# A change to a kernel

A Trainium2 kernel in raw Bass for eight cores. Each change is traced through the code before it is run; then its result is given, and at the end why.

## The inputs

The reference program's inputs, by name, type and shape, before any split over the cores:

~~~text
x: float32 [1, 2048, 256]
ctx_768: float32 [1, 1601, 192]
g_xattn: float32 [1]
g_ffn: float32 [1]
L0_xattn_Wq: float32 [256, 256]
L0_xattn_bq: float32 [256]
L0_xattn_Wk: float32 [192, 256]
L0_xattn_bk: float32 [256]
L0_xattn_Wv: float32 [192, 256]
L0_xattn_bv: float32 [256]
L0_xattn_Wo: float32 [256, 256]
L0_xattn_bo: float32 [256]
L0_ffn_router_W: float32 [2, 256, 6]
L0_ffn_router_b: float32 [2, 6]
L0_ffn_gate_bias: float32 [2, 6]
L0_ffn_exp_Wup: float32 [6, 256, 256]
L0_ffn_exp_bup: float32 [6, 256]
L0_ffn_exp_Wg: float32 [6, 256, 256]
L0_ffn_exp_bg: float32 [6, 256]
L0_ffn_exp_Wdown: float32 [6, 256, 256]
L0_ffn_exp_bdown: float32 [6, 256]
L0_ffn_share_Wup: float32 [256, 512]
L0_ffn_share_bup: float32 [512]
L0_ffn_share_Wg: float32 [256, 256]
L0_ffn_share_bg: float32 [256]
L0_ffn_share_Wdown: float32 [256, 256]
L0_ffn_share_bdown: float32 [256]
L0_ffn_norm_w: float32 [2, 256]
~~~

## The kernel

This version passes the check below. Parts that the changes do not touch are left out, as marked.

~~~python
from contextlib import ExitStack
import numpy as np
import concourse.bass as bass
from concourse import mybir
F32 = mybir.dt.float32
F32R = mybir.dt.float32r
ALU = mybir.AluOpType
ACT = mybir.ActivationFunctionType
AX = mybir.AxisListType
CORES = 8
P = 128
D = 256
C = D // P
NTOK = 2048
TOK = NTOK // CORES
TILES = TOK // P
DC = 192
DR = DC - P
KEYS = 1601
KPAD = KEYS + 1
KB = (KEYS + P - 1) // P
YN_HALF = (range(0, 7), range(7, KB))
SW = KEYS // 4
SB = [(0, SW), (SW, 2 * SW), (2 * SW, 3 * SW), (3 * SW, KPAD)]
TGRP = [range(0, 2), range(2, 6), range(6, 10), range(10, KB)]
NE = 6
ROUNDS = 2
UNITS = 2 + NE
SHARED = (1, 2)
DOWNS = UNITS - 1
DCOUNT = DOWNS - 1 + TILES
SCALE = 1.0 / float(np.sqrt(D // 8))
LN_EPS = 1e-5
RMS_EPS = 1e-6
A, B, E, A_LO = 0, 1, 2, 3
Y, YB, Y_LO, YE = 0, 1, 2, 3
PASSES = ((A, Y), (A_LO, Y), (A, Y_LO), (B, YB), (E, YE))
ONE_HI, ONE_LO = 64, 96
HI, LO = 0, 1
SUM_COL = DC
WQ = 0
WK = WQ + C * D
WV = WK + C * 3 * P
WO = WV + C * D
WA = WO + C * D
WARM = 2 * P
ATT_PARTS = (slice(WQ, WK), slice(WK, WV), slice(WV, WO), slice(WO, WA))
MAT = C * D
WMATS = [3, 4] + [3] * (NE - 1)
WSETS = len(WMATS)
LATE_SETS = (5, 6)
SPLIT_ORDER = [(0, 0), (1, 0), (0, 1), (1, 1), (1, 2), (2, 0), (3, 0), (2, 1), (0, 2), (4, 0), (3, 1), (1, 3),
               (5, 0), (4, 1), (2, 2), (6, 0), (5, 1), (3, 2), (6, 1), (4, 2), (5, 2), (6, 2)]
BEFORE_NORM = 6
BQ = 0
BU = BQ + C
BG = BU + C * UNITS
NCOL = BG + C * UNITS
R_RB = 0
R_GB = R_RB + NE * ROUNDS
R_G = R_GB + NE * ROUNDS
NROW = R_G + 2
W_HI, W_LO, W_HI2 = 0, 32, 64
TWO_HI, TWO_LO = 31, 96
LN_BANKS, Q_BANKS, Z_BANKS, VO_BANK = (0, 3), (1, 2), (0, 3, 1), 7
SCORE = ((4, 5, 6, 7), (0, 1, 2, 3))
U_BANK, UT_BANK, OUT_BANK = (4, 7), 5, (6, 4)
H_BANKS, G_BANKS, D_BANKS, R_BANK = (0, 1, 2), (3, 4), (5, 6), 7
XS_BANKS = (D_BANKS[0], G_BANKS[1])
WARM_START, WARM_GAP, WARM_NORM = 20, 3, 16
def weight_set(k):
    return k if k < SHARED[1] else k - 1
def up_mat(k):
    return 1 if k == SHARED[1] else 0
def gate_mat(k):
    return 2 if k in SHARED else 1
def down_mat(k):
    return 3 if k in SHARED else 2
def down_index(r, k):
    return DOWNS * r + (0 if k == 0 else k - 1)
def expert(k):
    return 0 if k == 0 else k - len(SHARED)
def late_unit(k):
    return 0 if k == 3 else k - 2
def wait(eng, sem, value):
    if value > 0:
        eng.wait_ge(sem, value)
def build(nc, x, ctxT, ctx, w_att, b_o, w_ffn, cols, rows, w_router, b_down, norm_rows, out):
    with ExitStack() as stack:
        place = [(nc.sbuf_base + 31) // 32 * 32]
        def at(name, shape, dt, offset):
            return nc.alloc_sbuf_tensor_at(name, shape, dt, offset=offset)
        def sb(name, shape, dt=F32):
            size = 4 * int(np.prod(shape[1:]))
            t = at(name, shape, dt, place[0])
            place[0] += (size + 31) // 32 * 32
            return t
        def sem(name):
            return stack.enter_context(nc.semaphore(name))
# ... lines 100 to 104 left out
        tri = sb("tri", [P, NE, NE])
        tanh_g = sb("tanh_g", [P, 2])
# ... lines 107 to 114 left out
        rsum = sb("rsum", [P, TILES])
        rsum2 = sb("rsum2", [P, TILES])
        rinv = sb("rinv", [P, TILES])
        scale_out = sb("scale_out", [P, TILES])
        bmax = sb("bmax", [P, TILES, 4])
        rmax = sb("rmax", [P, TILES])
        negm = sb("negm", [P, TILES])
        bn6 = sb("bn6", [P, 2, TILES, 6])
        mv = sb("mv", [P, 2, TILES, 2])
        var = sb("var", [P, 2, TILES])
        rstd = sb("rstd", [P, 2, TILES])
        sums = sb("sums", [P, TILES])
        root = sb("root", [P, TILES])
        rt_g = sb("rt_g", [P, TILES, NE])
        rt_b = sb("rt_b", [P, TILES, NE])
        rt_gt = sb("rt_gt", [P, TILES, NE, NE])
        rt_eq = sb("rt_eq", [P, TILES, NE, NE])
        rt_c = sb("rt_c", [P, TILES, NE])
        rt_s = sb("rt_s", [P, TILES])
        rt_w = sb("rt_w", [P, TILES, NE])
        rt_n = sb("rt_n", [P, TILES, NE])
        rt_wf = sb("rt_wf", [P, TILES, NE])
        x_in = sb("x_in", [P, TILES, D])
        u_low = at("u_low", [P, TILES, D], F32, place[0])
        x2 = sb("x2", [P, TILES, D])
        state = sb("state", [P, TILES, D])
        wa_hi = sb("wa_hi", [P, WA], F32R)
        wa_raw = at("wa_raw", [P, WA], F32, place[0])
        wa_lo = sb("wa_lo", [P, WA], F32R)
        bo_rows = sb("bo_rows", [P, C * D])
# ... lines 145 to 159 left out
        def place_set(s):
            w_hi[s] = sb(f"w_hi{s}", [P, WMATS[s] * MAT], F32R)
            w_raw[s] = at(f"w_raw{s}", [P, WMATS[s] * MAT], F32, place[0])
            w_lo[s] = sb(f"w_lo{s}", [P, WMATS[s] * MAT], F32R)
# ... lines 164 to 184 left out
        as0 = sb("as0", [P, C, TOK])
        a_hi = sb("a_hi", [P, 3, C, TOK], F32R)
        a_lo = sb("a_lo", [P, 3, C, TOK], F32R)
        acc = sb("acc", [P, TILES, D + 1])
        sq = sb("sq", [P, TILES, D + 1])
        wT = sb("wT", [P, TOK], F32R)
        assert place[0] <= end, (place[0], end)
        assert end <= nc.sbuf_usable_end, (end, nc.sbuf_usable_end)
        ps = stack.enter_context(nc.psum_tensor("ps", [P, 8, 512], F32))
        ld_cols, ld_rows, ld_norm, ld_bo, ld_small = (sem(n) for n in (
            "ld_cols", "ld_rows", "ld_norm", "ld_bo", "ld_small"))
        ld_x = [sem(f"ld_x{t}") for t in range(TILES)]
        ld_wa = [sem(f"ld_wa{n}") for n in range(len(ATT_PARTS))]
        ld_y = [sem(f"ld_y{b}") for b in range(len(SB))]
        ld_yn = [sem(f"ld_yn{h}") for h in range(2)]
        ld_w = [sem(f"ld_w{s}") for s in range(WSETS)]
        out_done = sem("out_done")
        zeroed, ident_done, warm_done, pads_done, tri_done, half_done, one_rows, twos, small_hi, small_lo = (sem(n) for n in (
            "zeroed", "ident_done", "warm_done", "pads_done", "tri_done", "half_done", "one_rows", "twos", "small_hi", "small_lo"))
# ... lines 204 to 207 left out
        w_split_hi = [sem(f"w_split_hi{s}") for s in range(WSETS)]
        w_split_lo = [sem(f"w_split_lo{s}") for s in range(WSETS)]
        tanh_done = sem("tanh_done")
        ln_st, ln_ag, ln_var, ln_rs, ln_done, lnT_mm, lnT_hi, lnT_lo = (sem(n) for n in (
            "ln_st", "ln_ag", "ln_var", "ln_rs", "ln_done", "lnT_mm", "lnT_hi", "lnT_lo"))
        q_mm, q_act, q_dve, z_mm, z_act, z_dve = (sem(n) for n in ("q_mm", "q_act", "q_dve", "z_mm", "z_act", "z_dve"))
        wvo_mm, wvo_sum, wvo_act, wvo_dve = (sem(n) for n in ("wvo_mm", "wvo_sum", "wvo_act", "wvo_dve"))
        s_mm, s_max, s_max4, s_neg, s_exp = (sem(n) for n in ("s_mm", "s_max", "s_max4", "s_neg", "s_exp"))
        t_mm, t_act, t_dve = (sem(n) for n in ("t_mm", "t_act", "t_dve"))
        sum_done, inv_done, gate_done, u_part, u_mm, u_dve, uT_mm, uT_act, uT_dve, o_mm, o_x2 = (sem(n) for n in (
            "sum_done", "inv_done", "gate_done", "u_part", "u_mm", "u_dve", "uT_mm", "uT_act", "uT_dve", "o_mm", "o_x2"))
        xT_mm, xs_act, xs_dve = (sem(n) for n in ("xT_mm", "xs_act", "xs_dve"))
        h_mm, h_act, h_dve, g_mm, g_act, a_mul, a_sum, a_act, a_dve, a_pool, d_mm = (sem(n) for n in (
            "h_mm", "h_act", "h_dve", "g_mm", "g_act", "a_mul", "a_sum", "a_act", "a_dve", "a_pool", "d_mm"))
        y_dve = [sem(f"y_dve{t}") for t in range(TILES)]
        r_mm, r_chain, r_tanh, r_sig, r_ready, wT_mm, wT_act = (sem(n) for n in (
            "r_mm", "r_chain", "r_tanh", "r_sig", "r_ready", "wT_mm", "wT_act"))
        eps_done, sq_act, ms_pool, y_norm, e_w, f_dve = (sem(n) for n in (
            "eps_done", "sq_act", "ms_pool", "y_norm", "e_w", "f_dve"))
        def f(ap):
            return ap.bitcast(F32)
        def mat(m):
            return slice(m * MAT, m * MAT + MAT)
        def yn_half(v, h):
            return v[:, YN_HALF[h][0]:YN_HALF[h][-1] + 1, :]
        def turned(t):
            return ps[:, XS_BANKS[t], 0:D].rearrange("p (c n) -> p c n", c=C)
        def down_place(r, k, t):
            if k == UNITS - 1:
                return (H_BANKS[(UNITS * r + k - 1) % 3], G_BANKS[0])[t], 0
            return D_BANKS[down_index(r, k) % 2], t * D
        block = stack.enter_context(nc.Block())
        @block.sync
        def _(sp):
            for t in range(TILES):
# ... lines 243 to 251 left out
            for h in range(2):
                sp.dma_start(yn_half(yn_raw[:, :, LO, :], h), yn_half(ctx, h)).then_inc(ld_yn[h], 16)
            sp.dma_start(rowp[:], rows.broadcast_to([P, NROW])).then_inc(ld_rows, 16)
            sp.dma_start(w_raw[0][:], w_ffn[:, 0:WMATS[0] * MAT]).then_inc(ld_w[0], 16)
            sp.dma_start(wr_raw[:], w_router).then_inc(ld_small, 16)
# ... lines 257 to 261 left out
            for s in range(1, WSETS):
                if s == LATE_SETS[0]:
                    sp.wait_ge(s_mm, TILES * len(SB))
                sp.dma_start(w_raw[s][:], w_ffn[:, first:first + WMATS[s] * MAT]).then_inc(ld_w[s], 16)
                first += WMATS[s] * MAT
                if s == 1:
                    sp.dma_start(w_rows[:], norm_rows.broadcast_to([P, ROUNDS * D])).then_inc(ld_norm, 16)
            ot = out.rearrange("(t p) d -> p t d", p=P)
            for t in range(TILES):
                sp.wait_ge(f_dve, t + 1)
                sp.dma_start(ot[:, t, :], x2[:, t, :]).then_inc(out_done, 16)
            sp.wait_ge(out_done, 16 * TILES)
        @block.gpsimd
        def _(pool):
# ... lines 276 to 288 left out
            def ln_root(n, t):
                pool.wait_ge(ln_var, TILES * n + t + 1)
                nc.gpsimd.tensor_tensor(rstd[:, n, t:t + 1], var[:, n, t:t + 1], half[:], ALU.pow).then_inc(ln_rs, 1)
            for t in range(TILES):
                ln_root(0, t)
# ... lines 294 to 327 left out
            def set_low(s, m):
                pool.wait_ge(w_split_hi[s], m + 1)
                nc.gpsimd.tensor_tensor(w_lo[s][:, mat(m)], w_raw[s][:, mat(m)], f(w_hi[s][:, mat(m)]),
                                        ALU.subtract).then_inc(w_split_lo[s], 1)
# ... lines 332 to 339 left out
            def norm_root(r, t):
                pool.wait_ge(sq_act, TILES * r + t + 1)
                nc.gpsimd.tensor_tensor(root[:, t:t + 1], sums[:, t:t + 1], half[:], ALU.pow).then_inc(ms_pool, 1)
# ... lines 343 to 351 left out
        def _(act):
            def weights_high(n):
                act.wait_ge(ld_wa[n], 16)
                nc.scalar.copy(wa_hi[:, ATT_PARTS[n]], wa_raw[:, ATT_PARTS[n]]).then_inc(wa_split_hi[n], 1)
            def context_high(b):
                lo, hi = SB[b]
                act.wait_ge(ld_y[b], 16)
                nc.scalar.copy(yk[:, Y:YB + 1, lo:hi], y_raw[:, :, lo:hi]).then_inc(y_hi, 1)
            def rows_high(h):
                act.wait_ge(ld_yn[h], 16)
                nc.scalar.copy(yn_half(yn[:, :, HI, :], h), yn_half(yn_raw[:, :, LO, :], h)).then_inc(yn_split_hi, 1)
            def set_high(s, m):
                act.wait_ge(ld_w[s], 16)
                nc.scalar.copy(w_hi[s][:, mat(m)], w_raw[s][:, mat(m)]).then_inc(w_split_hi[s], 1)
            weights_high(0)
            weights_high(2)
            weights_high(3)
            for c in range(C):
                act.wait_ge(lnT_mm, c + 1)
                nc.scalar.copy(xT_hi[:, c, :], ps[:, LN_BANKS[c], 0:TOK]).then_inc(lnT_hi, 1)
            weights_high(1)
            act.wait_ge(ld_cols, 16)
            for c in range(C):
                act.wait_ge(q_mm, c + 1)
                nc.scalar.activation(q_hi[:, c, :], ps[:, Q_BANKS[c], 0:TOK], ACT.Identity,
                                     bias=colp[:, BQ + c:BQ + c + 1]).then_inc(q_act, 1)
            context_high(0)
            context_high(1)
            for part in (A, B, E):
                act.wait_ge(z_mm, part + 1)
                nc.scalar.copy(zt[:, part, :], ps[:, Z_BANKS[part], 0:TOK]).then_inc(z_act, 1)
            context_high(2)
            context_high(3)
            rows_high(0)
            rows_high(1)
            act.wait_ge(ld_rows, 16)
            nc.scalar.activation(tanh_g[:], rowp[:, R_G:R_G + 2], ACT.Tanh).then_inc(tanh_done, 1)
            def exponent(t):
                act.wait_ge(s_neg, t + 1)
                first = SCORE[t][0]
                nc.scalar.activation(prob[t][:, 0:3 * SW].rearrange("p (b n) -> p b n", b=3), ps[:, first:first + 3, 0:SW],
                                     ACT.Exp, bias=negm[:, t:t + 1], scale=SCALE,
                                     accum_out=rsum[:, t:t + 1]).then_inc(s_exp, 1)
                nc.scalar.activation(prob[t][:, 3 * SW:KEYS], ps[:, first + 3, 0:KEYS - 3 * SW], ACT.Exp,
                                     bias=negm[:, t:t + 1], scale=SCALE,
                                     accum_out=rsum2[:, t:t + 1]).then_inc(s_exp, 1)
            def probs_high(t, i):
                n, k0 = len(TGRP[i]) * P, TGRP[i][0] * P
                act.wait_ge(t_mm, 4 * t + i + 1)
                nc.scalar.copy(pT_hi[t][:, k0:k0 + n], ps[:, SCORE[t][i], 0:n]).then_inc(t_act, 1)
            def values_high(t):
                act.wait_ge(uT_mm, t + 1)
                nc.scalar.copy(uT_hi[:, t], ps[:, UT_BANK, t * D:t * D + D].rearrange("p (c n) -> p c n", c=C)).then_inc(uT_act, 1)
            def sets_high(first, end):
                for s, m in SPLIT_ORDER[first:end]:
                    set_high(s, m)
            exponent(0)
            act.wait_ge(wvo_sum, 1)
            nc.scalar.copy(wvo_hi[:], vo[:].rearrange("p (c n) -> p c n", c=C)).then_inc(wvo_act, 1)
            for i in range(4):
                probs_high(0, i)
# ... lines 413 to 419 left out
            sets_high(2, 3)
            act.wait_ge(half_done, 1)
            nc.scalar.activation(warm[:], half[:], ACT.Silu)
            sets_high(3, 5)
            values_high(1)
            sets_high(5, 11)
            def input_high(r, t):
                act.wait_ge(xT_mm, TILES * r + t + 1)
                nc.scalar.copy(xT_hi[:, :, t * P:t * P + P], turned(t)).then_inc(xs_act, 1)
            def after_up(r, k):
                n = UNITS * r + k
                wait(act, g_mm, n - 1)
                act.wait_ge(h_mm, n + 1)
                for c in range(C):
                    nc.scalar.activation(h_hi[:, n % 2, c, :], ps[:, H_BANKS[n % 3], c * TOK:c * TOK + TOK], ACT.Identity,
                                         bias=colp[:, BU + C * k + c:BU + C * k + c + 1]).then_inc(h_act, 1)
            def after_gate(r, k):
                n = UNITS * r + k
                wait(act, a_mul, C * (n - 1))
                act.wait_ge(g_mm, n + 1)
                for c in range(C):
                    nc.scalar.activation(sg[:, n % 2, c, :], ps[:, G_BANKS[n % 2], c * TOK:c * TOK + TOK], ACT.Silu,
                                         bias=colp[:, BG + C * k + c:BG + C * k + c + 1]).then_inc(g_act, 1)
            def activated_high(r, k):
                n, m = UNITS * r + k, down_index(r, k)
                if m >= 3:
                    round_, unit = divmod(m - 3, DOWNS)
                    act.wait_ge(d_mm, DCOUNT * round_ + unit + 1 + (TILES - 1 if unit == DOWNS - 1 else 0))
                if k == UNITS - 1:
                    for c in range(C):
                        act.wait_ge(a_mul, C * n + c + 1)
                        nc.scalar.copy(a_hi[:, m % 3, c], aa[:, m % 2, c]).then_inc(a_act, 1)
                else:
                    if k == SHARED[1]:
                        act.wait_ge(a_sum, r + 1)
                    else:
                        act.wait_ge(a_mul, C * n + C)
                    nc.scalar.copy(a_hi[:, m % 3], aa[:, m % 2]).then_inc(a_act, C)
            def squares(r, t):
                act.wait_ge(eps_done, 1)
                act.wait_ge(y_dve[t], DOWNS * (r + 1))
                nc.scalar.activation(sq[:, t, :], acc[:, t, :], ACT.Square, scale=1.0 / float(np.sqrt(D)), accum_out=sums[:, t:t + 1]).then_inc(sq_act, 1)
            LATER = [14, 15, 17, 18, 19, 20, 21, 22, 22]
            for r in range(ROUNDS):
                for t in range(TILES):
                    input_high(r, t)
                if r == 0:
                    sets_high(11, 13)
                after_up(r, 0)
                if r == 0:
                    sets_high(13, 14)
                for k in range(UNITS):
                    if k == 4:
                        act.wait_ge(wT_mm, r + 1)
                        nc.scalar.copy(wT[:], ps[:, R_BANK, 0:TOK]).then_inc(wT_act, 1)
                    if k < UNITS - 1:
                        after_up(r, k + 1)
                    if k == SHARED[1]:
                        activated_high(r, 0)
                    after_gate(r, k)
                    if k == 1:
                        act.wait_ge(r_sig, r + 1)
                        nc.scalar.activation(rt_w[:], rt_w[:], ACT.Tanh, scale=0.5).then_inc(r_tanh, 1)
                    if k == 3:
                        activated_high(r, SHARED[1])
                    if k >= 3:
                        activated_high(r, k)
                    if r == 0:
                        sets_high(LATER[k], LATER[k + 1])
                for t in range(TILES):
                    squares(r, t)
        @block.vector
        def _(dve):
            nc.vector.memset(f(warm_rows[:]), 1.0).then_inc(warm_done, 1)
            for t in range(TILES):
                dve.wait_ge(ld_x[t], 16)
                nc.vector.bn_stats(bn6[:, 0, t, :], x_in[:, t, :]).then_inc(ln_st, 1)
                dve.wait_ge(ln_st, t + 1)
                nc.vector.bn_aggr(mv[:, 0, t, :], bn6[:, 0, t, :]).then_inc(ln_ag, 1)
                dve.wait_ge(ln_ag, t + 1)
                nc.vector.tensor_scalar(var[:, 0, t:t + 1], mv[:, 0, t, 1:2], LN_EPS, None, ALU.add).then_inc(ln_var, 1)
            def weights_low(n):
                dve.wait_ge(wa_split_hi[n], 1)
                nc.vector.tensor_tensor(wa_lo[:, ATT_PARTS[n]], wa_raw[:, ATT_PARTS[n]], f(wa_hi[:, ATT_PARTS[n]]),
                                        ALU.subtract).then_inc(wa_split_lo[n], 1)
            def context_low(b):
                lo, hi = SB[b]
                dve.wait_ge(y_hi, b + 1)
                nc.vector.tensor_tensor(yk[:, Y_LO, lo:hi], y_raw[:, 0, lo:hi], f(yk[:, Y, lo:hi]), ALU.subtract).then_inc(y_lo, 1)
            for t in range(TILES):
                dve.wait_ge(ln_rs, t + 1)
                nc.vector.tensor_scalar(ln_xn[:, t, :], x_in[:, t, :], mv[:, 0, t, 0:1], rstd[:, 0, t:t + 1],
                                        ALU.subtract, ALU.mult).then_inc(ln_done, 1)
            weights_low(0)
            weights_low(2)
# ... lines 515 to 520 left out
            for c in range(C):
                dve.wait_ge(q_act, c + 1)
                nc.vector.scalar_tensor_tensor(out=q_lo[:, c, :], in0=ps[:, Q_BANKS[c], 0:TOK],
                                               scalar=colp[:, BQ + c:BQ + c + 1], in1=f(q_hi[:, c, :]),
                                               op0=ALU.add, op1=ALU.subtract).then_inc(q_dve, 1)
            dve.wait_ge(wvo_mm, 1)
            dve.wait_ge(ld_bo, 16)
            nc.vector.tensor_tensor(vo[:], ps[:, VO_BANK, :], bo_rows[:], ALU.add).then_inc(wvo_sum, 1)
            context_low(0)
            dve.wait_ge(z_act, 1)
            nc.vector.tensor_tensor(zt[:, A_LO, :], ps[:, Z_BANKS[A], 0:TOK], f(zt[:, A, :]), ALU.subtract).then_inc(z_dve, 1)
            for part, rows_ in ((B, slice(DR, P)), (E, slice(ONE_LO, ONE_LO + 1))):
                dve.wait_ge(z_act, part + 1)
                nc.vector.tensor_tensor(zt[rows_, part, :], ps[rows_, Z_BANKS[part], 0:TOK], f(zt[rows_, part, :]),
                                        ALU.subtract).then_inc(z_dve, 1)
                if part == B:
                    context_low(1)
            def bank_max(t, b):
                lo, hi = SB[b]
                dve.wait_ge(s_mm, 4 * t + b + 1)
                nc.vector.tensor_reduce(bmax[:, t, b:b + 1], ps[:, SCORE[t][b], 0:min(hi, KEYS) - lo], AX.X,
                                        ALU.max).then_inc(s_max, 1)
            def neg_max(t):
                dve.wait_ge(s_max, 4 * t + 4)
                nc.vector.tensor_reduce(rmax[:, t:t + 1], bmax[:, t, :], AX.X, ALU.max).then_inc(s_max4, 1)
                dve.wait_ge(s_max4, t + 1)
                nc.vector.tensor_scalar(negm[:, t:t + 1], rmax[:, t:t + 1], -SCALE, None, ALU.mult).then_inc(s_neg, 1)
            def probs_low(t, i):
                n, k0 = len(TGRP[i]) * P, TGRP[i][0] * P
                dve.wait_ge(t_act, 4 * t + i + 1)
                nc.vector.tensor_tensor(pT_lo[t][:, k0:k0 + n], ps[:, SCORE[t][i], 0:n], f(pT_hi[t][:, k0:k0 + n]),
                                        ALU.subtract).then_inc(t_dve, 1)
            def inverse(t):
                one = slice(t, t + 1)
                total = u32[:, t, SUM_COL:SUM_COL + 1]
                dve.wait_ge(s_exp, 2 * t + 2)
                if t == 0:
                    dve.wait_ge(zeroed, 6)
                    dve.wait_ge(tanh_done, 1)
                nc.vector.tensor_tensor(total, rsum[:, one], rsum2[:, one], ALU.add).then_inc(sum_done, 1)
                dve.wait_ge(sum_done, t + 1)
                nc.vector.reciprocal(rinv[:, one], total).then_inc(inv_done, 1)
                dve.wait_ge(inv_done, t + 1)
                nc.vector.tensor_tensor(scale_out[:, one], rinv[:, one], tanh_g[:, 0:1], ALU.mult).then_inc(gate_done, 1)
            def values(t):
                dve.wait_ge(u_mm, t + 1)
                nc.vector.tensor_copy(u_low[:, t, 0:DC], ps[:, U_BANK[t], DC:2 * DC]).then_inc(u_part, 1)
                dve.wait_ge(u_part, t + 1)
                nc.vector.tensor_tensor(u32[:, t, 0:DC], ps[:, U_BANK[t], 0:DC], u_low[:, t, 0:DC], ALU.add).then_inc(u_dve, 1)
            def values_low(t):
                dve.wait_ge(uT_act, t + 1)
                nc.vector.tensor_tensor(uT_lo[:, t], ps[:, UT_BANK, t * D:t * D + D].rearrange("p (c n) -> p c n", c=C),
                                        f(uT_hi[:, t]), ALU.subtract).then_inc(uT_dve, 1)
            def residual(t):
                dve.wait_ge(o_mm, t + 1)
                dve.wait_ge(gate_done, t + 1)
                nc.vector.scalar_tensor_tensor(out=x2[:, t, :], in0=ps[:, OUT_BANK[t], 0:D], scalar=scale_out[:, t:t + 1],
                                               in1=x_in[:, t, :], op0=ALU.mult, op1=ALU.add).then_inc(o_x2, 1)
                dve.wait_ge(o_x2, t + 1)
                nc.vector.bn_stats(bn6[:, 1, t, :], x2[:, t, :]).then_inc(ln_st, 1)
            def variance(t):
                dve.wait_ge(ln_st, TILES + t + 1)
                nc.vector.bn_aggr(mv[:, 1, t, :], bn6[:, 1, t, :]).then_inc(ln_ag, 1)
                dve.wait_ge(ln_ag, TILES + t + 1)
                nc.vector.tensor_scalar(var[:, 1, t:t + 1], mv[:, 1, t, 1:2], LN_EPS, None, ALU.add).then_inc(ln_var, 1)
            def normed(t):
                dve.wait_ge(ln_rs, TILES + t + 1)
                nc.vector.tensor_scalar(state[:, t, :], x2[:, t, :], mv[:, 1, t, 0:1], rstd[:, 1, t:t + 1],
                                        ALU.subtract, ALU.mult).then_inc(ln_done, 1)
            def rows_low():
                dve.wait_ge(yn_split_hi, 1)
                nc.vector.tensor_tensor(yn_half(yn[:, :, LO, :], 0), yn_half(yn_raw[:, :, LO, :], 0), f(yn_half(yn[:, :, HI, :], 0)),
                                        ALU.subtract).then_inc(yn_split_lo[0], 1)
            context_low(2)
            bank_max(0, 0)
            context_low(3)
            for b in range(1, 4):
# ... lines 598 to 626 left out
            def input_low(r, t):
                dve.wait_ge(xs_act, TILES * r + t + 1)
                nc.vector.tensor_tensor(xT_lo[:, :, t * P:t * P + P], turned(t), f(xT_hi[:, :, t * P:t * P + P]),
                                        ALU.subtract).then_inc(xs_dve, 1)
            def h_low(r, k):
                n = UNITS * r + k
                dve.wait_ge(h_act, C * n + C)
                for c in range(C):
                    nc.vector.scalar_tensor_tensor(out=h_lo[:, n % 2, c, :], in0=ps[:, H_BANKS[n % 3], c * TOK:c * TOK + TOK],
                                                   scalar=colp[:, BU + C * k + c:BU + C * k + c + 1],
                                                   in1=f(h_hi[:, n % 2, c, :]), op0=ALU.add, op1=ALU.subtract).then_inc(h_dve, 1)
            def activated(r, k):
                n, m = UNITS * r + k, down_index(r, k)
                if k != SHARED[0]:
                    wait(dve, a_dve, C * (m - 1))
                for c in range(C):
                    dve.wait_ge(g_act, C * n + c + 1)
                    dst = as0[:, c, :] if k == SHARED[0] else aa[:, m % 2, c, :]
                    nc.vector.scalar_tensor_tensor(out=dst, in0=ps[:, H_BANKS[n % 3], c * TOK:c * TOK + TOK],
                                                   scalar=colp[:, BU + C * k + c:BU + C * k + c + 1],
                                                   in1=sg[:, n % 2, c, :], op0=ALU.add, op1=ALU.mult).then_inc(a_mul, 1)
            def shared_sum(r):
                dve.wait_ge(a_mul, C * (UNITS * r + SHARED[1]) + C)
                m = down_index(r, SHARED[1])
                nc.vector.tensor_tensor(aa[:, m % 2], aa[:, m % 2], as0[:], ALU.add).then_inc(a_sum, 1)
            def activated_low(r, k):
                m = down_index(r, k)
                chunks = slice(1, C) if k == UNITS - 1 else slice(0, C)
                dve.wait_ge(a_act, C * m + C)
                nc.vector.tensor_tensor(a_lo[:, m % 3, chunks], aa[:, m % 2, chunks], f(a_hi[:, m % 3, chunks]),
                                        ALU.subtract).then_inc(a_dve, C)
            CHAIN = 12
            def link(instruction, r, step):
                instruction.then_inc(r_chain, 1)
                dve.wait_ge(r_chain, CHAIN * r + step)
            def selected(r):
                def per_tile(first):
                    return rowp[:, first + r * NE:first + r * NE + NE].unsqueeze(1).broadcast_to([P, TILES, NE])
                if r == 0:
                    dve.wait_ge(ld_rows, 16)
                    dve.wait_ge(tri_done, 1)
                dve.wait_ge(r_mm, TILES * (r + 1))
                gates = ps[:, R_BANK, 0:TILES * P].rearrange("p (t n) -> p t n", t=TILES)
                link(nc.vector.tensor_tensor(rt_g[:], gates[:, :, 0:NE], per_tile(R_RB), ALU.add), r, 1)
                link(nc.vector.tensor_tensor(rt_g[:], gates[:, :, NE:2 * NE], rt_g[:], ALU.add), r, 2)
                link(nc.vector.tensor_tensor(rt_b[:], rt_g[:], per_tile(R_GB), ALU.add), r, 3)
                mine = rt_b[:].unsqueeze(3).broadcast_to([P, TILES, NE, NE])
                other = rt_b[:].unsqueeze(2).broadcast_to([P, TILES, NE, NE])
                nc.vector.tensor_tensor(rt_gt[:], other, mine, ALU.is_gt).then_inc(r_chain, 1)
                link(nc.vector.tensor_tensor(rt_eq[:], other, mine, ALU.is_equal), r, 5)
                link(nc.vector.tensor_tensor(rt_eq[:], rt_eq[:], tri[:].unsqueeze(1).broadcast_to([P, TILES, NE, NE]), ALU.mult), r, 6)
            def gate_difference(r):
                link(nc.vector.tensor_tensor(rt_gt[:], rt_gt[:], rt_eq[:], ALU.add), r, 7)
                link(nc.vector.tensor_reduce(rt_n[:], rt_gt[:], AX.X, ALU.add), r, 8)
                link(nc.vector.scalar_tensor_tensor(out=rt_w[:], in0=rt_n[:], scalar=2.0, in1=rt_g[:],
                                                    op0=ALU.is_lt, op1=ALU.mult), r, 9)
                link(nc.vector.tensor_reduce(rt_s[:], rt_w[:], AX.X, ALU.add), r, 10)
                nc.vector.scalar_tensor_tensor(out=rt_w[:], in0=rt_g[:], scalar=2.0,
                                               in1=rt_s[:].unsqueeze(2).broadcast_to([P, TILES, NE]),
                                               op0=ALU.mult, op1=ALU.subtract).then_inc(r_sig, 1)
                nc.vector.tensor_scalar(rt_c[:], rt_n[:], 2.0, 0.5, ALU.is_lt, ALU.mult).then_inc(r_chain, 1)
            def route(r):
                dve.wait_ge(r_tanh, r + 1)
                dve.wait_ge(r_chain, CHAIN * r + CHAIN - 1)
                for t in range(TILES):
                    wait(dve, y_dve[t], DOWNS * r)
                nc.vector.scalar_tensor_tensor(out=rt_wf[:], in0=rt_w[:], scalar=1.0, in1=rt_c[:],
                                               op0=ALU.add, op1=ALU.mult).then_inc(r_chain, 1)
                dve.wait_ge(r_chain, CHAIN * r + CHAIN)
                if r == 0:
                    dve.wait_ge(twos, 2)
                both = wp[:].rearrange("p t (h n) -> p t h n", n=W_HI2)[:, :, :, W_HI:W_HI + NE]
                nc.vector.tensor_copy(both.bitcast(F32R), rt_wf[:].unsqueeze(2).broadcast_to([P, TILES, 2, NE])).then_inc(r_ready, 1)
                dve.wait_ge(r_ready, 2 * r + 1)
                nc.vector.tensor_tensor(wp[:, :, W_LO:W_LO + NE], rt_wf[:], wp[:, :, W_HI:W_HI + NE], ALU.subtract).then_inc(r_ready, 1)
            def accumulate(r, k, tiles=range(TILES)):
                m = down_index(r, k)
                if k == 0:
                    dve.wait_ge(ln_done if r == 0 else y_norm, 2 * TILES if r == 0 else TILES * r)
                    dve.wait_ge(r_chain, CHAIN * r + CHAIN)
                for t in tiles:
                    if k == UNITS - 1:
# ... lines 709 to 716 left out
                    if k == SHARED[1]:
                        nc.vector.tensor_tensor(acc[:, t, 0:D], part, acc[:, t, 0:D], ALU.add).then_inc(y_dve[t], 1)
                    else:
                        nc.vector.scalar_tensor_tensor(out=acc[:, t, 0:D], in0=part, scalar=rt_wf[:, t, expert(k):expert(k) + 1],
                                                       in1=before[:, t, 0:D], op0=ALU.mult, op1=ALU.add).then_inc(y_dve[t], 1)
            for r in range(ROUNDS):
                for t in range(TILES):
# ... lines 724 to 751 left out
                if r < ROUNDS - 1:
                    for t in range(TILES):
                        dve.wait_ge(ms_pool, TILES * r + t + 1)
                        nc.vector.scalar_tensor_tensor(out=state[:, t, :], in0=acc[:, t, 0:D], scalar=root[:, t:t + 1],
                                                       in1=w_rows[:, r * D:r * D + D], op0=ALU.mult, op1=ALU.mult).then_inc(y_norm, 1)
            last = ROUNDS - 1
            for t in range(TILES):
# ... lines 759 to 767 left out
        def _(pe):
            def passes(dst, pairs, start=False, stop=False):
                for i, (left, right) in enumerate(pairs):
                    last = nc.tensor.matmul(dst, left, right, start=(start and i == 0), stop=(stop and i == len(pairs) - 1))
                return last
            def with_moving_high(terms):
                return [pair for wh, wl, vh, vl in terms for pair in ((wh, vh), (wl, vh))]
            def with_moving_low(terms):
                return [(wh, vl) for wh, wl, vh, vl in terms]
            def with_stationary_high(terms):
                return [pair for wh, wl, vh, vl in terms for pair in ((wh, vh), (wh, vl))]
            def with_stationary_low(terms):
                return [(wl, vh) for wh, wl, vh, vl in terms]
            def halves(start, n):
                return wa_hi[:, start:start + n], wa_lo[:, start:start + n]
            def keep_warm(n, bank):
                for _ in range(n):
                    nc.tensor.matmul(ps[:, bank, 0:WARM], warm_rows[:, 0:P], warm_rows[:], start=True, stop=True)
# ... lines 786 to 847 left out
            def prob_transposes(t):
                pe.wait_ge(pads_done, TILES)
                pe.wait_ge(s_exp, 2 * t + 2)
                for i, group in enumerate(TGRP):
                    for n, kb in enumerate(group):
                        m = nc.tensor.transpose(ps[:, SCORE[t][i], n * P:n * P + P], prob[t][:, kb * P:kb * P + P], ident[:])
                    m.then_inc(t_mm, 1)
            def value_product(t, i):
# ... lines 856 to 869 left out
                if i == len(TGRP) - 1:
                    m.then_inc(u_mm, 1)
            def value_transposes(t):
                pe.wait_ge(u_dve, t + 1)
                if t == 0:
                    pe.wait_ge(t_dve, 2)
                for c in range(C):
                    m = nc.tensor.transpose(ps[:, UT_BANK, t * D + c * P:t * D + c * P + P], u32[:, t, c * P:c * P + P], ident[:])
                m.then_inc(uT_mm, 1)
            def attention_out(t):
                pe.wait_ge(uT_act, t + 1)
                if t == 0:
                    pe.wait_ge(wvo_dve, 1)
                    pe.wait_ge(t_dve, 3)
                terms = [(uT_hi[:, t, c, :], uT_lo[:, t, c, :], wvo_hi[:, c, :], wvo_lo[:, c, :]) for c in range(C)]
                passes(ps[:, OUT_BANK[t], 0:D], with_stationary_high(terms), start=True)
                pe.wait_ge(uT_dve, t + 1)
                passes(ps[:, OUT_BANK[t], 0:D], with_stationary_low(terms), stop=True).then_inc(o_mm, 1)
            def input_transposes(r, t):
                if r == 0:
                    pe.wait_ge(ln_done, TILES + t + 1)
                    pe.wait_ge(t_dve, 4 * t + 4)
                else:
                    pe.wait_ge(y_norm, TILES * (r - 1) + t + 1)
                for c in range(C):
                    m = nc.tensor.transpose(ps[:, XS_BANKS[t], c * P:c * P + P], state[:, t, c * P:c * P + P], ident[:])
                m.then_inc(xT_mm, 1)
# ... lines 897 to 911 left out
            def w(s, m, c, e):
                start = (m * C + c) * D + e * P
                return w_hi[s][:, start:start + P], w_lo[s][:, start:start + P]
            def up(r, k):
# ... lines 916 to 923 left out
                for e in range(C):
# ... lines 925 to 927 left out
                    if k == 0:
                        pe.wait_ge(xs_dve, TILES * (r + 1))
                    m = passes(dst, with_moving_low(terms), stop=True)
                m.then_inc(h_mm, 1)
            def gate(r, k):
                n, s = UNITS * r + k, weight_set(k)
                if r == 0:
                    pe.wait_ge(w_split_lo[s], gate_mat(k) + 1)
                wait(pe, g_act, C * (n - 1))
                for e in range(C):
                    dst = ps[:, G_BANKS[n % 2], e * TOK:e * TOK + TOK]
                    terms = [w(s, gate_mat(k), c, e) + (h_hi[:, n % 2, c, :], h_lo[:, n % 2, c, :]) for c in range(C)]
                    pe.wait_ge(h_act, C * n + C)
                    passes(dst, with_moving_high(terms), start=True)
                    pe.wait_ge(h_dve, C * n + C)
                    m = passes(dst, with_moving_low(terms), stop=True)
                m.then_inc(g_mm, 1)
            def down(r, k):
                m, s = down_index(r, k), weight_set(k)
# ... lines 947 to 952 left out
                for t in range(TILES):
# ... lines 954 to 970 left out
                    if t == TILES - 1 or k == UNITS - 1:
                        i.then_inc(d_mm, 1)
            def gates(t):
                return ps[:, R_BANK, t * P:t * P + 2 * NE]
            def gates_of_high(r, t):
                pe.wait_ge(xs_act, TILES * r + t + 1)
                if r == 0:
                    pe.wait_ge(small_lo, 1)
                else:
                    pe.wait_ge(wT_act, r)
                for c in range(C):
                    nc.tensor.matmul(gates(t), xT_hi[:, c, t * P:t * P + P], wr[:, r, c, :, :].rearrange("p h e -> p (h e)"),
                                     start=(c == 0), stop=False)
            def gates_of_low(r, t):
                pe.wait_ge(xs_dve, TILES * r + t + 1)
                for c in range(C):
                    m = nc.tensor.matmul(gates(t)[:, 0:NE], xT_lo[:, c, t * P:t * P + P], wr[:, r, c, HI, :],
                                         start=False, stop=(c == C - 1))
                m.then_inc(r_mm, 1)
            def router_weights(r):
                pe.wait_ge(r_ready, 2 * (r + 1))
                for t in range(TILES):
                    m = nc.tensor.transpose(ps[:, R_BANK, t * P:t * P + P], wp[:, t, :], ident[:])
                m.then_inc(wT_mm, 1)
# ... lines 995 to 1014 left out
def kernel(**inputs):
# ... lines 1016 to 1018 left out
    def rows_by_partition(w):
        k = w.shape[0] // P
        return w.reshape(k, P, w.shape[1]).transpose(1, 0, 2).reshape(P, k * w.shape[1])
    def columns(v):
        return v.reshape(-1, C, P).transpose(2, 0, 1).reshape(P, -1)
# ... lines 1024 to 1056 left out
    args = [nc.dram_tensor(k, v.shape, mybir.dt.from_np(v.dtype), kind="ExternalInput").ap() for k, v in in_maps[0].items()]
    o = nc.dram_tensor("out", (TOK, D), F32, kind="ExternalOutput").ap()
# ... lines 1059 to 1062 left out
~~~

## The check

Each version is built for the chip and then run in the instruction-level simulator with its race detector on. The run must end, and the outputs must be finite and agree with the reference within bounds. A version can fail by a data race, a semaphore race, a deadlock, NaN or inf, wrong values, a read of memory that it has not written, or a refusal by the build. The simulator fills memory that was never written with NaN and refuses most reads of bytes that still belong to an earlier tile.

## Change 1, to the kernel above

~~~diff
--- before.py
+++ after.py
@@ -125,14 +125,8 @@
         rstd = sb("rstd", [P, 2, TILES])
         sums = sb("sums", [P, TILES])
         root = sb("root", [P, TILES])
-        rt_g = sb("rt_g", [P, TILES, NE])
-        rt_b = sb("rt_b", [P, TILES, NE])
-        rt_gt = sb("rt_gt", [P, TILES, NE, NE])
-        rt_eq = sb("rt_eq", [P, TILES, NE, NE])
         rt_c = sb("rt_c", [P, TILES, NE])
         rt_s = sb("rt_s", [P, TILES])
-        rt_w = sb("rt_w", [P, TILES, NE])
-        rt_n = sb("rt_n", [P, TILES, NE])
         rt_wf = sb("rt_wf", [P, TILES, NE])
         x_in = sb("x_in", [P, TILES, D])
         u_low = at("u_low", [P, TILES, D], F32, place[0])
@@ -191,6 +185,14 @@
         assert place[0] <= end, (place[0], end)
         assert end <= nc.sbuf_usable_end, (end, nc.sbuf_usable_end)
         ps = stack.enter_context(nc.psum_tensor("ps", [P, 8, 512], F32))
+        def router_part(first, square=False):
+            n = TILES * NE * (NE if square else 1)
+            part = ps[:, R_BANK, TOK + first:TOK + first + n]
+            if square:
+                return part.rearrange("p (t a b) -> p t a b", t=TILES, a=NE)
+            return part.rearrange("p (t a) -> p t a", t=TILES)
+        rt_g, rt_b, rt_n, rt_w = (router_part(TILES * NE * i) for i in range(4))
+        rt_gt, rt_eq = (router_part(TILES * NE * (4 + NE * i), True) for i in range(2))
         ld_cols, ld_rows, ld_norm, ld_bo, ld_small = (sem(n) for n in (
             "ld_cols", "ld_rows", "ld_norm", "ld_bo", "ld_small"))
         ld_x = [sem(f"ld_x{t}") for t in range(TILES)]
@@ -214,8 +216,8 @@
         wvo_mm, wvo_sum, wvo_act, wvo_dve = (sem(n) for n in ("wvo_mm", "wvo_sum", "wvo_act", "wvo_dve"))
         s_mm, s_max, s_max4, s_neg, s_exp = (sem(n) for n in ("s_mm", "s_max", "s_max4", "s_neg", "s_exp"))
         t_mm, t_act, t_dve = (sem(n) for n in ("t_mm", "t_act", "t_dve"))
-        sum_done, inv_done, gate_done, u_part, u_mm, u_dve, uT_mm, uT_act, uT_dve, o_mm, o_x2 = (sem(n) for n in (
-            "sum_done", "inv_done", "gate_done", "u_part", "u_mm", "u_dve", "uT_mm", "uT_act", "uT_dve", "o_mm", "o_x2"))
+        sum_done, inv_done, gate_done, u_part, u_mm, u_dve, uT_mm, uT_act, uT_dve, o_mm, o_x2, x2_kept = (sem(n) for n in (
+            "sum_done", "inv_done", "gate_done", "u_part", "u_mm", "u_dve", "uT_mm", "uT_act", "uT_dve", "o_mm", "o_x2", "x2_kept"))
         xT_mm, xs_act, xs_dve = (sem(n) for n in ("xT_mm", "xs_act", "xs_dve"))
         h_mm, h_act, h_dve, g_mm, g_act, a_mul, a_sum, a_act, a_dve, a_pool, d_mm = (sem(n) for n in (
             "h_mm", "h_act", "h_dve", "g_mm", "g_act", "a_mul", "a_sum", "a_act", "a_dve", "a_pool", "d_mm"))
@@ -230,6 +232,8 @@
             return slice(m * MAT, m * MAT + MAT)
         def yn_half(v, h):
             return v[:, YN_HALF[h][0]:YN_HALF[h][-1] + 1, :]
+        def attended(t):
+            return ps[:, OUT_BANK[t], TOK:TOK + D]
         def turned(t):
             return ps[:, XS_BANKS[t], 0:D].rearrange("p (c n) -> p c n", c=C)
         def down_place(r, k, t):
@@ -426,6 +430,9 @@
             def input_high(r, t):
                 act.wait_ge(xT_mm, TILES * r + t + 1)
                 nc.scalar.copy(xT_hi[:, :, t * P:t * P + P], turned(t)).then_inc(xs_act, 1)
+            def keep_attended(t):
+                act.wait_ge(o_x2, t + 1)
+                nc.scalar.copy(x2[:, t, :], attended(t)).then_inc(x2_kept, 1)
             def after_up(r, k):
                 n = UNITS * r + k
                 wait(act, g_mm, n - 1)
@@ -464,6 +471,8 @@
                 for t in range(TILES):
                     input_high(r, t)
                 if r == 0:
+                    for t in range(TILES):
+                        keep_attended(t)
                     sets_high(11, 13)
                 after_up(r, 0)
                 if r == 0:
@@ -479,7 +488,7 @@
                     after_gate(r, k)
                     if k == 1:
                         act.wait_ge(r_sig, r + 1)
-                        nc.scalar.activation(rt_w[:], rt_w[:], ACT.Tanh, scale=0.5).then_inc(r_tanh, 1)
+                        nc.scalar.activation(rt_w, rt_w, ACT.Tanh, scale=0.5).then_inc(r_tanh, 1)
                     if k == 3:
                         activated_high(r, SHARED[1])
                     if k >= 3:
@@ -557,11 +566,11 @@
                 if t == 0:
                     dve.wait_ge(zeroed, 6)
                     dve.wait_ge(tanh_done, 1)
-                nc.vector.tensor_tensor(total, rsum[:, one], rsum2[:, one], ALU.add).then_inc(sum_done, 1)
+                nc.vector.tensor_scalar(total, rsum[:, one], rsum2[:, one], None, ALU.add).then_inc(sum_done, 1)
                 dve.wait_ge(sum_done, t + 1)
                 nc.vector.reciprocal(rinv[:, one], total).then_inc(inv_done, 1)
                 dve.wait_ge(inv_done, t + 1)
-                nc.vector.tensor_tensor(scale_out[:, one], rinv[:, one], tanh_g[:, 0:1], ALU.mult).then_inc(gate_done, 1)
+                nc.vector.tensor_scalar(scale_out[:, one], rinv[:, one], tanh_g[:, 0:1], None, ALU.mult).then_inc(gate_done, 1)
             def values(t):
                 dve.wait_ge(u_mm, t + 1)
                 nc.vector.tensor_copy(u_low[:, t, 0:DC], ps[:, U_BANK[t], DC:2 * DC]).then_inc(u_part, 1)
@@ -574,10 +583,10 @@
             def residual(t):
                 dve.wait_ge(o_mm, t + 1)
                 dve.wait_ge(gate_done, t + 1)
-                nc.vector.scalar_tensor_tensor(out=x2[:, t, :], in0=ps[:, OUT_BANK[t], 0:D], scalar=scale_out[:, t:t + 1],
+                nc.vector.scalar_tensor_tensor(out=attended(t), in0=attended(t), scalar=scale_out[:, t:t + 1],
                                                in1=x_in[:, t, :], op0=ALU.mult, op1=ALU.add).then_inc(o_x2, 1)
                 dve.wait_ge(o_x2, t + 1)
-                nc.vector.bn_stats(bn6[:, 1, t, :], x2[:, t, :]).then_inc(ln_st, 1)
+                nc.vector.bn_stats(bn6[:, 1, t, :], attended(t)).then_inc(ln_st, 1)
             def variance(t):
                 dve.wait_ge(ln_st, TILES + t + 1)
                 nc.vector.bn_aggr(mv[:, 1, t, :], bn6[:, 1, t, :]).then_inc(ln_ag, 1)
@@ -585,7 +594,7 @@
                 nc.vector.tensor_scalar(var[:, 1, t:t + 1], mv[:, 1, t, 1:2], LN_EPS, None, ALU.add).then_inc(ln_var, 1)
             def normed(t):
                 dve.wait_ge(ln_rs, TILES + t + 1)
-                nc.vector.tensor_scalar(state[:, t, :], x2[:, t, :], mv[:, 1, t, 0:1], rstd[:, 1, t:t + 1],
+                nc.vector.tensor_scalar(state[:, t, :], attended(t), mv[:, 1, t, 0:1], rstd[:, 1, t:t + 1],
                                         ALU.subtract, ALU.mult).then_inc(ln_done, 1)
             def rows_low():
                 dve.wait_ge(yn_split_hi, 1)
@@ -667,30 +676,30 @@
                     dve.wait_ge(tri_done, 1)
                 dve.wait_ge(r_mm, TILES * (r + 1))
                 gates = ps[:, R_BANK, 0:TILES * P].rearrange("p (t n) -> p t n", t=TILES)
-                link(nc.vector.tensor_tensor(rt_g[:], gates[:, :, 0:NE], per_tile(R_RB), ALU.add), r, 1)
-                link(nc.vector.tensor_tensor(rt_g[:], gates[:, :, NE:2 * NE], rt_g[:], ALU.add), r, 2)
-                link(nc.vector.tensor_tensor(rt_b[:], rt_g[:], per_tile(R_GB), ALU.add), r, 3)
-                mine = rt_b[:].unsqueeze(3).broadcast_to([P, TILES, NE, NE])
-                other = rt_b[:].unsqueeze(2).broadcast_to([P, TILES, NE, NE])
-                nc.vector.tensor_tensor(rt_gt[:], other, mine, ALU.is_gt).then_inc(r_chain, 1)
-                link(nc.vector.tensor_tensor(rt_eq[:], other, mine, ALU.is_equal), r, 5)
-                link(nc.vector.tensor_tensor(rt_eq[:], rt_eq[:], tri[:].unsqueeze(1).broadcast_to([P, TILES, NE, NE]), ALU.mult), r, 6)
+                link(nc.vector.tensor_tensor(rt_g, gates[:, :, 0:NE], per_tile(R_RB), ALU.add), r, 1)
+                link(nc.vector.tensor_tensor(rt_g, gates[:, :, NE:2 * NE], rt_g, ALU.add), r, 2)
+                link(nc.vector.tensor_tensor(rt_b, rt_g, per_tile(R_GB), ALU.add), r, 3)
+                mine = rt_b.unsqueeze(3).broadcast_to([P, TILES, NE, NE])
+                other = rt_b.unsqueeze(2).broadcast_to([P, TILES, NE, NE])
+                nc.vector.tensor_tensor(rt_gt, other, mine, ALU.is_gt).then_inc(r_chain, 1)
+                link(nc.vector.tensor_tensor(rt_eq, other, mine, ALU.is_equal), r, 5)
+                link(nc.vector.tensor_tensor(rt_eq, rt_eq, tri[:].unsqueeze(1).broadcast_to([P, TILES, NE, NE]), ALU.mult), r, 6)
             def gate_difference(r):
-                link(nc.vector.tensor_tensor(rt_gt[:], rt_gt[:], rt_eq[:], ALU.add), r, 7)
-                link(nc.vector.tensor_reduce(rt_n[:], rt_gt[:], AX.X, ALU.add), r, 8)
-                link(nc.vector.scalar_tensor_tensor(out=rt_w[:], in0=rt_n[:], scalar=2.0, in1=rt_g[:],
+                link(nc.vector.tensor_tensor(rt_gt, rt_gt, rt_eq, ALU.add), r, 7)
+                link(nc.vector.tensor_reduce(rt_n, rt_gt, AX.X, ALU.add), r, 8)
+                link(nc.vector.scalar_tensor_tensor(out=rt_w, in0=rt_n, scalar=2.0, in1=rt_g,
                                                     op0=ALU.is_lt, op1=ALU.mult), r, 9)
-                link(nc.vector.tensor_reduce(rt_s[:], rt_w[:], AX.X, ALU.add), r, 10)
-                nc.vector.scalar_tensor_tensor(out=rt_w[:], in0=rt_g[:], scalar=2.0,
+                link(nc.vector.tensor_reduce(rt_s[:], rt_w, AX.X, ALU.add), r, 10)
+                nc.vector.scalar_tensor_tensor(out=rt_w, in0=rt_g, scalar=2.0,
                                                in1=rt_s[:].unsqueeze(2).broadcast_to([P, TILES, NE]),
                                                op0=ALU.mult, op1=ALU.subtract).then_inc(r_sig, 1)
-                nc.vector.tensor_scalar(rt_c[:], rt_n[:], 2.0, 0.5, ALU.is_lt, ALU.mult).then_inc(r_chain, 1)
+                nc.vector.tensor_scalar(rt_c[:], rt_n, 2.0, 0.5, ALU.is_lt, ALU.mult).then_inc(r_chain, 1)
             def route(r):
                 dve.wait_ge(r_tanh, r + 1)
                 dve.wait_ge(r_chain, CHAIN * r + CHAIN - 1)
                 for t in range(TILES):
                     wait(dve, y_dve[t], DOWNS * r)
-                nc.vector.scalar_tensor_tensor(out=rt_wf[:], in0=rt_w[:], scalar=1.0, in1=rt_c[:],
+                nc.vector.scalar_tensor_tensor(out=rt_wf[:], in0=rt_w, scalar=1.0, in1=rt_c[:],
                                                op0=ALU.add, op1=ALU.mult).then_inc(r_chain, 1)
                 dve.wait_ge(r_chain, CHAIN * r + CHAIN)
                 if r == 0:
@@ -882,9 +891,9 @@
                     pe.wait_ge(wvo_dve, 1)
                     pe.wait_ge(t_dve, 3)
                 terms = [(uT_hi[:, t, c, :], uT_lo[:, t, c, :], wvo_hi[:, c, :], wvo_lo[:, c, :]) for c in range(C)]
-                passes(ps[:, OUT_BANK[t], 0:D], with_stationary_high(terms), start=True)
+                passes(attended(t), with_stationary_high(terms), start=True)
                 pe.wait_ge(uT_dve, t + 1)
-                passes(ps[:, OUT_BANK[t], 0:D], with_stationary_low(terms), stop=True).then_inc(o_mm, 1)
+                passes(attended(t), with_stationary_low(terms), stop=True).then_inc(o_mm, 1)
             def input_transposes(r, t):
                 if r == 0:
                     pe.wait_ge(ln_done, TILES + t + 1)
@@ -934,6 +943,8 @@
                 if r == 0:
                     pe.wait_ge(w_split_lo[s], gate_mat(k) + 1)
                 wait(pe, g_act, C * (n - 1))
+                if n == 1:
+                    pe.wait_ge(x2_kept, TILES)
                 for e in range(C):
                     dst = ps[:, G_BANKS[n % 2], e * TOK:e * TOK + TOK]
                     terms = [w(s, gate_mat(k), c, e) + (h_hi[:, n % 2, c, :], h_lo[:, n % 2, c, :]) for c in range(C)]
~~~

### Trace

1. The diff, hunk by hunk.
- Six router tensors (`rt_g`, `rt_b`, `rt_n`, `rt_w`, `rt_gt`, `rt_eq`) leave SBUF and become views of PSUM bank `R_BANK` = 7, from column `TOK` = 256. `rt_c`, `rt_s` and `rt_wf` stay in SBUF.
- Semaphore `x2_kept` is new.
- `attended(t)` is columns 256:512 of `OUT_BANK[t]`, which is bank 6 for t=0 and bank 4 for t=1.
- ScalarE gains `keep_attended(t)`, called in round 0 after both `input_high`.
- The Tanh on `rt_w` now reads and writes bank 7.
- `inverse` uses `tensor_scalar` with a pointer scalar in two places.
- `residual`, its `bn_stats` and `normed` work on `attended(t)` instead of `x2`.
- `selected`, `gate_difference` and `route` drop `[:]` and use the PSUM views.
- `attention_out` writes columns 256:512. `gate` waits for `x2_kept` at n == 1.

2. Bounds of the router views. TILES * NE = 12. The four small parts start at 256, 268, 280 and 292. `rt_gt` starts at 256+48 = 304 and covers 72 columns, to 376. `rt_eq` starts at 256+120 = 376 and ends at 448. Nothing overlaps, and 448 is below 512. The gates use 0:12 and 128:140, and the router transposes use 0:256, so the bytes are disjoint. SBUF use shrinks, so space is no issue.

3. Does a `start=True` matmul in bank 7 destroy the router values? It clears written-bits over the bank, not data. The round 1 gates wait for `wT_act` 1, which follows `wT_mm`, then `r_ready` 2, then `route(0)`, the last reader of `rt_w`. Later users of bank 7 do not destroy a live value.

4. First writes. `rt_g` is written by chain step 1, `rt_b` by 3, `rt_gt` and `rt_eq` before 6, `rt_n` by 8 and `rt_w` by 9, each before its first read. `attended(t)` is written by the matmuls before `o_mm`. Every access is fp32, so the 4-byte rule for PSUM writes holds for both engines. No GpSimd instruction printed here touches these names.

5. `inverse`. `rsum2[:, one]` and `tanh_g[:, 0:1]` are [P, 1] fp32 pointer scalars. The sum and product are the same, with the same waits on `s_exp`, `tanh_done` and `inv_done`. Sound.

6. Bytes of `x2`. `u_low` is placed at the same offset as `x2`. `keep_attended(0)` waits for `o_x2` 1, which needs `o_mm` 1. That needs `uT_act` 1, `uT_mm` 1 and `u_dve` 1, so `values(0)` has finished reading `u_low[:, 0]`. The same path holds for t=1. The final use of `x2` is partly left out, but `gate` n=1 cannot run before `x2_kept` 2, and all of the later work depends on that gate.

7. Is `attended(t)` overwritten before it is kept? Bank 4 serves turned(1) at columns 0:256, then gate n=1 on all 512. The first is byte-disjoint and the second waits for `x2_kept` 2. Bank 6 first serves down index 1, whose activation comes from a later unit. PE cannot hang on the new wait: ScalarE reaches `keep_attended` after `xT_mm` 2, and both `input_high` calls precede gate n=1. Values survive and no cycle appears.

8. Bank 4 by engine, round 0. `input_transposes(0, 1)` waits for `ln_done` 2+1+1 = 4, so `normed(1)` has finished reading `attended(1)` before PE writes bank 4. PE against VectorE is ordered there.

9. Bank 4, ScalarE against VectorE. After `input_high(0, 1)` raises `xs_act` to 2, ScalarE issues `keep_attended(0)` (bank 6) and then `keep_attended(1)`, which reads bank 4 after `o_x2` 2, long since met. VectorE's `input_low(0, 1)` waits for exactly `xs_act` 2, then reads `turned(1)`, bank 4 columns 0:256. Does anything order the two reads? `keep_attended` waits only for `o_x2`, and `input_low` only for `xs_act`. Neither waits for `xs_dve` or `x2_kept`. Both cover 128 partitions, so every quadrant is shared. The Trainium skill's PSUM page counts two reads by ScalarE and VectorE on one bank and quadrant as a collision, disjoint columns included. `keep_attended(0)` offers only a short delay, and `input_low(0, 0)` may hold VectorE back by about as much. The pair is unordered.

10. Bank 7 at the Tanh. VectorE issues the `rt_w` difference with `.then_inc(r_sig, 1)`, then immediately `nc.vector.tensor_scalar(rt_c[:], rt_n, ...)`, which now reads bank 7. ScalarE waits for `r_sig` r+1 and runs the Tanh, which reads and writes bank 7 at 292:304. When both tensors were in SBUF at separate bytes this was harmless. Now a ScalarE write and a VectorE read of one bank run with no wait between them, in r=0 and again in r=1. `route` waits for `r_tanh`, but that comes after the `rt_c` instruction. ScalarE may arrive late because of `after_gate(r, 1)`, but it may also be waiting already; nothing orders the pair.

11. Legality of the inputs. `tensor_tensor(rt_g, gates[:, :, NE:2 * NE], rt_g, ...)` takes two tensor inputs from PSUM. So do both comparisons of `other` with `mine`, the sum of `rt_gt` and `rt_eq`, and the `rt_n`/`rt_g` product. `values` in the same kernel copies one half to `u_low` first, avoiding this. The skill states that VectorE may take at most one tensor input from PSUM and that the second reads as zeros with no error. On the chip `rt_g` would lose its high product and biases, and the `other`/`mine` comparisons would not compare experts, so routing is wrong. Whether the build refuses this, or the simulator returns zeros, is not stated.

12. The `residual` forms have one PSUM tensor (`attended(t)`) and one SBUF tensor (`x_in`), which is legal. The in-place update has equal input and output patterns. `bn_stats` waits for `o_x2` and `normed` waits for `ln_rs`.

13. Weighing. Steps 9 and 10 are bank conflicts between ScalarE and VectorE with no ordering edge. Step 9 comes earlier in the run than the routing chain. Step 11 is certain on every schedule as a broken hardware rule, but the skill's account is silent wrong data, seen only in results, unless the build rejects it. The race detector should meet the bank 4 pair, or else the bank 7 pair, before outputs are compared. The forecast is a PSUM bank conflict, with a build refusal or wrong values as the alternatives. A pass would need the checker to enforce neither rule.

Verdict before the run: it fails with a data race (chance of passing: 17 in 100).

### Result

The version was refused by the build.

~~~text
AssertionError: tensor_tensor: in0 and in1 cannot both be in PSUM; an instruction reads at most one non-scalar input from PSUM (copy one to SBUF first)
  line 1070, in kernel: build(nc, *args, o)
  line 500, in build: @block.vector
  line 735, in _: selected(r)
  line 680, in selected: link(nc.vector.tensor_tensor(rt_g, gates[:, :, NE:2 * NE], rt_g, ALU.add), r, 2)
~~~

## Trying a fix

Step 11 found it: `in0 and in1 cannot both be in PSUM` meets chain step 2, with `gates` and `rt_g` both in bank 7. `rt_g`, `rt_b` and `rt_eq` need SBUF; this also clears the later pairs. Steps 9 and 10's unordered accesses to banks 4 and 7 need ordering.

~~~diff
--- before.py
+++ after.py
@@ -126,4 +126,7 @@
         sums = sb("sums", [P, TILES])
         root = sb("root", [P, TILES])
+        rt_g = sb("rt_g", [P, TILES, NE])[:]
+        rt_b = sb("rt_b", [P, TILES, NE])[:]
+        rt_eq = sb("rt_eq", [P, TILES, NE, NE])[:]
         rt_c = sb("rt_c", [P, TILES, NE])
         rt_s = sb("rt_s", [P, TILES])
@@ -192,6 +195,6 @@
                 return part.rearrange("p (t a b) -> p t a b", t=TILES, a=NE)
             return part.rearrange("p (t a) -> p t a", t=TILES)
-        rt_g, rt_b, rt_n, rt_w = (router_part(TILES * NE * i) for i in range(4))
-        rt_gt, rt_eq = (router_part(TILES * NE * (4 + NE * i), True) for i in range(2))
+        rt_n, rt_w = (router_part(TILES * NE * i) for i in range(2))
+        rt_gt = router_part(TILES * NE * 2, True)
         ld_cols, ld_rows, ld_norm, ld_bo, ld_small = (sem(n) for n in (
             "ld_cols", "ld_rows", "ld_norm", "ld_bo", "ld_small"))
@@ -472,9 +475,9 @@
                     input_high(r, t)
                 if r == 0:
-                    for t in range(TILES):
-                        keep_attended(t)
                     sets_high(11, 13)
                 after_up(r, 0)
                 if r == 0:
+                    for t in range(TILES):
+                        keep_attended(t)
                     sets_high(13, 14)
                 for k in range(UNITS):
@@ -691,8 +694,8 @@
                                                     op0=ALU.is_lt, op1=ALU.mult), r, 9)
                 link(nc.vector.tensor_reduce(rt_s[:], rt_w, AX.X, ALU.add), r, 10)
+                link(nc.vector.tensor_scalar(rt_c[:], rt_n, 2.0, 0.5, ALU.is_lt, ALU.mult), r, 11)
                 nc.vector.scalar_tensor_tensor(out=rt_w, in0=rt_g, scalar=2.0,
                                                in1=rt_s[:].unsqueeze(2).broadcast_to([P, TILES, NE]),
                                                op0=ALU.mult, op1=ALU.subtract).then_inc(r_sig, 1)
-                nc.vector.tensor_scalar(rt_c[:], rt_n, 2.0, 0.5, ALU.is_lt, ALU.mult).then_inc(r_chain, 1)
             def route(r):
                 dve.wait_ge(r_tanh, r + 1)
~~~

Every printed router instruction now has at most one PSUM tensor input. `r_chain` still gains 12 a round, and `r_sig` now follows the `rt_c` read. `keep_attended` follows `h_mm` 1, which follows `xs_dve` 2, and still precedes gate n=1, so no cycle appears. SBUF use stays below the original. The main risk is a left-out warm-up matmul or accumulate that meets banks 4, 6 or 7. A pass is likelier than not. Chance of passing: 77 in 100.

The patched version passed the check.

The run confirms that the patched version builds and passes; it was not run on a chip. The patch cures the fault, but three of the six router tensors return to SBUF, and `keep_attended` and the `rt_w` difference run later. "need SBUF" is too strong: one input of each pair outside PSUM is enough, so `rt_gt` could have moved instead of `rt_eq`. No run tested the two ordering hunks alone.

## Why change 1 failed

The rule that decides is that a VectorE instruction reads at most one non-scalar input from PSUM. The build asserts it, and the Trainium skill's PSUM page states the same limit. Chain step 1 passes because `per_tile(R_RB)` comes from `rowp` in SBUF; step 2 is the first instruction without such a partner. Before the change, `rt_g` and the other router tensors were in SBUF, so only `gates` came from PSUM.

On a chip. The build refuses this version, so no program exists and nothing reaches a chip.

The trace in hindsight. Step 11 found the cause and all five instructions, then left it open: "Whether the build refuses this, or the simulator returns zeros, is not stated." Step 13 ranked an unordered pair above it. That inverted the order: an illegal operand pair is met while the instruction is being made, on every schedule, before any race can be observed. The printed code showed `gates` and `rt_g` both sliced from `ps`, and the check counts a refusal by the build among the ways to fail.

Steps 9 and 10 describe unordered bank accesses that no run of the failing version could reach. The patched version orders both: `keep_attended` follows `after_up(r, 0)`, whose wait for `h_mm` 1 stands behind `xs_dve` 2, and the `rt_c` instruction completes before the one that raises `r_sig`. Its pass does not show whether the check would have reported either pair.

To carry over. When a change moves working tensors from SBUF to PSUM, list the memory of both tensor inputs of every VectorE instruction that reads them. A `tensor_tensor` or `scalar_tensor_tensor` pair with both in PSUM is a build refusal and ranks ahead of any possible bank conflict.
